# A change to a kernel

A Trainium2 kernel in raw Bass. Each change is traced through the code before it is run; then its result is given, and at the end why.

## The inputs

The reference program's inputs, by name, type and shape:

~~~text
x: float32 [4, 256, 256]
itok_BxS_13_99985: int32 [4, 256]
ctx_2048: float32 [4, 256, 256]
itok_BxS_0_1023: int32 [4, 256]
mask_BxSx4224_bf0: bool [4, 256, 528]
L0_ffn_gate_w: float32 [256, 768]
L0_ffn_up_w: float32 [256, 768]
L0_ffn_down_w: float32 [768, 256]
L0_ffn_gate_scale: float32 [768]
L0_ffn_up_scale: float32 [768]
L0_ffn_down_scale: float32 [256]
L1_ffn_w1: float32 [704, 256]
L1_ffn_w2: float32 [256, 704]
L1_ffn_w3: float32 [704, 256]
L2_xattn_wq: float32 [256, 256]
L2_xattn_wk: float32 [256, 256]
L2_xattn_wv: float32 [256, 256]
L2_xattn_wo: float32 [256, 256]
L2_ffn_gate_w: float32 [1024, 256]
L2_ffn_gate_b: float32 [1024]
L2_ffn_val_w: float32 [1024, 256]
L2_ffn_val_b: float32 [1024]
L2_ffn_out_w: float32 [256, 1024]
L2_ffn_out_b: float32 [256]
L3_xattn_W_kvc: float32 [256, 64]
L3_xattn_W_dq: float32 [256, 96]
L3_xattn_W_uq: float32 [96, 2048]
L3_xattn_W_qr: float32 [96, 1024]
L3_xattn_W_uk: float32 [64, 2048]
L3_xattn_W_kr: float32 [64, 64]
L3_xattn_W_uv: float32 [64, 2048]
L3_xattn_W_o: float32 [2048, 256]
L3_ffn_gate_w: float32 [256, 64]
L3_ffn_gate_proj_w: float32 [64, 256, 96]
L3_ffn_up_proj_w: float32 [64, 256, 96]
L3_ffn_down_proj_w: float32 [64, 96, 256]
~~~

## The kernel

This version passes the check below. Parts that the changes do not touch are left out, as marked.

~~~python
from contextlib import ExitStack
import numpy as np
import concourse.bass as bass
from concourse import mybir
F32 = mybir.dt.float32
F32R = mybir.dt.float32r
BF16 = mybir.dt.bfloat16
F16 = mybir.dt.float16
FP8 = mybir.dt.float8e4
I32 = mybir.dt.int32
U32 = mybir.dt.uint32
ALU = mybir.AluOpType
ACT = mybir.ActivationFunctionType
AX = mybir.AxisListType
P = 128
# ... lines 16 to 18 left out
MAGIC = 12582912.0
HALF = 1536.0
MAGIC_HALF = MAGIC + 0x6600
FAR = -float(2.0 ** 100)
E7 = 64
CAP = 192
FIRST, LAST = 4, 62
LOWS = 5
ROW = 288
S8, W8, BASE = D, D + 8, D + 16
# ... lines 29 to 34 stand in the diff
WN = (("w1", 1408, 704 * 256), ("w3", 1408, 704 * 256), ("w2", 1536, 704 * 256), ("g2", 2048, 1 << 18),
      ("v2", 2048, 1 << 18), ("o2", 2048, 1 << 18))
def expert(n):
    shift = FIRST + E7 - LAST
    return n if n < FIRST else n + shift - FIRST if n < LAST else n - LAST + FIRST
class Count:
    def __init__(self, sem, base):
        self.sem, self.base = sem, base
    def at(self, n):
        return self.sem, self.base + n
# ... lines 45 to 59 left out
        self.nc, self.at = nc, at
# ... lines 61 to 73 left out
def memory(nc, ctx, m):
# ... lines 75 to 82 left out
    m.ident, m.ones, m.before = [a(n, [P, P]) for n in ("ident", "ones", "before")]
# ... lines 84 to 139 left out
    m.su2, m.ri2 = [[a(f"{n}2{i}", [P, 2, 4]) for i in range(2)] for n in ("su", "ri")]
# ... lines 141 to 179 left out
    a.at = al.at
# ... lines 181 to 204 left out
    m.p6n = [a(f"p6n{i}", [P, 4, 128]) for i in range(5)]
    m.mn6n, m.su6n, m.ri6n = [[a(f"{n}6n{i}", [P, 4]) for i in range(5)] for n in ("mn", "su", "ri")]
# ... lines 207 to 214 left out
    m.mn6, m.su6, m.ri6 = [[a(f"{n}6{i}", [P, 2]) for i in range(5)] for n in ("mn", "su", "ri")]
# ... lines 216 to 298 left out
    T.matmul(out, lh, rh, start=first, stop=False, **kw)
    T.matmul(out, lh, rl, start=False, stop=False, **kw)
    return T.matmul(out, ll, rh, start=False, stop=last, **kw)
def low_half(a, n):
    return a.bitcast(BF16).rearrange("p (n two) -> p n two", two=2)[:, 0:n, 0]
class Norm:
    def __init__(self, nc, m, sig, turned=True, rows=None, width=1.0, shifted=0, late=False):
# ... lines 306 to 313 left out
        V, m = self.nc.vector, self.m
# ... lines 315 to 319 left out
        V, m = self.nc.vector, self.m
# ... lines 321 to 323 left out
    def gpsimd_rstd(self, g):
        G, m = self.nc.gpsimd, self.m
        p = slice(2 * g, 2 * g + 2)
        G.wait_ge(*self.var.at(g + 1))
        G.tensor_tensor(m.rs[:, p], m.ve[:, p], m.neghalf[:], ALU.pow).then_inc(self.rstd.sem, 1)
    def vector_apply(self, g):
        V, m = self.nc.vector, self.m
# ... lines 331 to 359 left out
        T, m = self.nc.tensor, self.m
# ... lines 361 to 368 left out
    def scalar_high(self, g):
        A, m = self.nc.scalar, self.m
        A.wait_ge(*self.tr.at(g + 1))
        A.copy(m.HTh[:, :, 256 * g:256 * g + 256],
               m.B[g % 2][:].rearrange("p (c n) -> p c n", c=2)).then_inc(self.hth.sem, 1)
    def vector_low(self, g):
        V, m = self.nc.vector, self.m
        w = slice(256 * g, 256 * g + 256)
        V.wait_ge(*self.hth.at(g + 1))
        V.tensor_tensor(m.HTl[:, :, w], m.B[g % 2][:].rearrange("p (c n) -> p c n", c=2),
                        m.HTh[:, :, w].bitcast(F32), ALU.subtract).then_inc(self.htl.sem, 1)
    def vector_rest(self, x):
        self.vector_stats(7, x(7))
        self.vector_var(3)
        self.vector_low(2)
        self.vector_apply(3)
    def gpsimd(self):
        for g in range(4):
            self.gpsimd_rstd(g)
def begin(nc, io, m, sig):
# ... lines 389 to 395 left out
    def sync():
# ... lines 397 to 412 left out
        for e in range(expert(FIRST), E7, 8):
            n = min(8, E7 - e)
            S.dma_start(m.buf_in[e * CAP:(e + n) * CAP, :].rearrange("(p r) n -> p r n", r=2 * n),
                        m.zt[0:96, :].unsqueeze(1).to_broadcast([96, 2 * n, ROW])).then_inc(m.zeroed.sem, 16)
# ... lines 417 to 439 left out
def l0x(nc, io, m, sig):
    T, V, A, G, B = nc.tensor, nc.vector, nc.scalar, nc.gpsimd, m.B
    norm = m.norm = Norm(nc, m, sig, shifted=4, late=True)
# ... lines 443 to 447 left out
    ge, em, few = sig("segment", 4), sig("token_masks", 4), sig("places", 7)
# ... lines 449 to 451 left out
    upc, gatec, hidc, hidch, hidcl, downc = [sig(n, 2) for n in (
        "scores", "exps", "masked", "heads_hi", "heads_lo", "heads")]
# ... lines 454 to 459 left out
    def tensor_ranks():
# ... lines 461 to 464 left out
        T.matmul(B[7][:, 32:32 + 3 * NT], m.tot24[:].to_broadcast([3 * NT, P]), m.before[0:3 * NT, 0:3 * NT],
                 start=False, stop=True)
        T.matmul(B[7][:, 64:64 + 3 * NT], m.tot24[:].to_broadcast([3 * NT, P]), m.before[0:3 * NT, 1:1 + 3 * NT],
# ... lines 468 to 484 left out
    def tensor_up(n):
        T.wait_ge(*norm.htl.at(2 * n + 2))
        T.wait_ge(*m.ctl.at(1))
        for f in range(2):
            for c in range(2):
                i = mm3(T, B[2 + 2 * n + f][:], m.CTh[:, 3, c, f * 128:f * 128 + 128],
                        m.CTl[:, 3, c, f * 128:f * 128 + 128], m.HTh[:, c, n * 512:n * 512 + 512],
                        m.HTl[:, c, n * 512:n * 512 + 512], c == 0, c == 1)
            i.then_inc(up.sem, 1)
# ... lines 494 to 517 left out
    def tensor_down(n):
        T.wait_ge(*hidl.at(2 * n + 2))
        if n == 0:
            T.wait_ge(*norm.htl.at(4))
        for j in range(2):
            b = 4 * n + j
            for i2 in range(2):
                q = (2 * j + i2) * 128
                for f in range(2):
                    i = mm3(T, B[b][:, i2 * 256:i2 * 256 + 256], m.u0h[n][:, f, q:q + 128], m.u0l[n][:, f, q:q + 128],
                            m.CTh[:, 3, f, :], m.CTl[:, 3, f, :], f == 0, f == 1)
            i.then_inc(down.sem, 1)
# ... lines 530 to 534 left out
        for t in range(4 * n, 4 * n + 4):
            i = T.matmul(spread_bank(t), m.pickT[:, t, :], m.yc[2][:], start=True, stop=True)
            if t % 2:
                i.then_inc(spread.sem, 1)
    def tensor():
        T.wait_ge(*m.const.at(14))
        tensor_ranks()
        norm.tensor_turn(0)
        norm.tensor_turn(1)
        norm.tensor_turn(2)
# ... lines 545 to 558 stand in the diff
        nxt.tensor_turn(0)
        nxt.tensor_turn(1)
        m.l0f_up(0)
        T.wait_ge(*x.at(12))
    def scalar_context(k):
        if k == 0:
            A.wait_ge(*m.ld_ctxT3.at(16))
        if k == 1:
            A.wait_ge(*m.ld_ctxT.at(16))
        A.copy(m.CTh[:, order[k]], m.CT[:, order[k]]).then_inc(m.cth.sem, 1)
    def scalar_gate(n):
        for f in range(2):
            A.wait_ge(*up.at(2 * n + f + 1))
            if n:
                A.wait_ge(*hid.at(f + 1))
            A.activation(m.sl[f][:], B[2 + 2 * n + f][:], ACT.Silu).then_inc(gate.sem, 1)
    def scalar_high(n):
        for f in range(2):
            A.wait_ge(*hid.at(2 * n + f + 1))
            A.copy(m.u0h[n][:, f, :], m.u0[n][:, f, :]).then_inc(hidh.sem, 1)
# ... lines 579 to 594 left out
    def scalar():
        scalar_context(0)
        norm.scalar_high(0)
        norm.scalar_high(1)
        norm.scalar_apply(2)
        norm.scalar_apply(3)
        norm.scalar_high(2)
        norm.scalar_high(3)
        for k in range(1, 4):
            scalar_context(k)
# ... lines 605 to 619 stand in the diff
        nxt.scalar_high(1)
    def vector_masks():
        V.wait_ge(*m.ld_ids.at(16))
        V.tensor_copy(m.idf[:], m.ids[:]).then_inc(ge.sem, 1)
        V.wait_ge(*ge.at(1))
        for k in range(3):
            V.tensor_scalar(m.ge[:, k, :], m.idf[:], 3125.0 * (k + 1), None, ALU.is_ge).then_inc(ge.sem, 1)
        V.wait_ge(*ge.at(4))
        V.tensor_scalar(m.em[:, 0, :], m.ge[:, 0, :], -1.0, 1.0, ALU.mult, ALU.add).then_inc(em.sem, 1)
# ... lines 629 to 642 left out
    def vector_owners():
        ends = B[7][:, 64:64 + 3 * NT].rearrange("p (e t) -> p e t", t=NT)[:, :, NT - 1]
        V.tensor_scalar(m.under[:], ends, m.own[:, 0:1], None, ALU.is_gt).then_inc(few.sem, 1)
        V.tensor_scalar(m.bad[:, 2, :], B[7][:, 63 + 3 * NT:64 + 3 * NT].to_broadcast([P, NT]), float(FEW), BAD, ALU.is_gt,
# ... lines 647 to 653 left out
    def vector_hidden(n):
        for f in range(2):
            V.wait_ge(*gate.at(2 * n + f + 1))
            V.tensor_tensor(m.u0[n][:, f, :], B[2 + 2 * n + f][:], m.sl[f][:], ALU.mult).then_inc(hid.sem, 1)
# ... lines 658 to 691 left out
    def vector():
# ... lines 693 to 702 left out
        norm.vector_apply(1)
        norm.vector_low(0)
        vector_stats(6)
        vector_stats(7)
        norm.vector_low(1)
        vector_owners()
        norm.vector_low(2)
        norm.vector_low(3)
        V.wait_ge(*rowh.at(1))
# ... lines 712 to 723 stand in the diff
        vector_add(0)
        vector_add_few(0)
        vector_next(0)
        vector_add_few(1)
        vector_next(1)
        nxt.vector_apply(0)
        nxt.vector_apply(1)
        vector_add(1)
        nxt.vector_low(0)
        nxt.vector_low(1)
# ... lines 734 to 745 left out
    def gpsimd():
        norm.gpsimd_rstd(0)
        gpsimd_context(0)
        norm.gpsimd_rstd(1)
        norm.gpsimd_rstd(2)
        norm.gpsimd_shift(2)
        norm.gpsimd_rstd(3)
# ... lines 753 to 760 left out
        nxt.gpsimd_rstd(0)
        nxt.gpsimd_rstd(1)
    m.l0x_over = x.at(16)
    return {"tensor": tensor, "scalar": scalar, "vector": vector, "gpsimd": gpsimd}
def l0x_wide(nc, io, m, sig):
    T, V, A, G, B = nc.tensor, nc.vector, nc.scalar, nc.gpsimd, m.B
    norm = m.norm = Norm(nc, m, sig)
# ... lines 768 to 776 left out
    def tensor_up(k):
        n, e = divmod(k, 4)
        if e == 0:
            T.wait_ge(*norm.htl.at(2 * n + 2))
        if n == 0:
            T.wait_ge(*m.ctl.at(e + 1))
        for f in range(2):
            b = bank(k, f)
            for c in range(2):
                i = mm3(T, B[b][:], m.CTh[:, e, c, f * 128:f * 128 + 128], m.CTl[:, e, c, f * 128:f * 128 + 128],
                        m.HTh[:, c, n * 512:n * 512 + 512], m.HTl[:, c, n * 512:n * 512 + 512], c == 0, c == 1)
            i.then_inc(up.sem, 1)
    def tensor_down(k):
        n, e = divmod(k, 4)
        T.wait_ge(*hidl.at(2 * k + 2))
        for j in range(2):
            b = (0, 1, 6, 7)[(2 * k + j) % 4]
            if k == 0:
                T.wait_ge(*norm.htl.at(3 + j))
            if k == 6:
                T.wait_ge(*nxt.htl.at(1 + j))
            for i2 in range(2):
                q = (2 * j + i2) * 128
                for f in range(2):
                    i = mm3(T, B[b][:, i2 * 256:i2 * 256 + 256], m.u0h[k % 2][:, f, q:q + 128],
                            m.u0l[k % 2][:, f, q:q + 128], m.CTh[:, e, f, :], m.CTl[:, e, f, :], f == 0, f == 1)
            i.then_inc(down.sem, 1)
# ... lines 804 to 874 left out
    def vector():
# ... lines 876 to 881 left out
        norm.vector_low(0)
        vector_context(0)
        norm.vector_low(1)
# ... lines 885 to 890 left out
        for k in range(9):
# ... lines 892 to 899 left out
            if k == 7:
                nxt.vector_low(0)
                nxt.vector_low(1)
# ... lines 903 to 907 left out
            if k == 0:
                norm.vector_low(2)
                norm.vector_low(3)
# ... lines 911 to 922 left out
    def gpsimd():
        norm.gpsimd()
        for k in range(8):
# ... lines 926 to 929 left out
            if k == 5:
                nxt.gpsimd_rstd(0)
                nxt.gpsimd_rstd(1)
    m.l0x_over = hidl.at(16)
    return {"tensor": tensor, "scalar": scalar, "vector": vector, "gpsimd": gpsimd}
def l0f(nc, io, m, sig):
    T, V, A, G, S, B = nc.tensor, nc.vector, nc.scalar, nc.gpsimd, nc.sync, m.B
    norm = m.next_norm
# ... lines 938 to 940 left out
    m.norm = norm
# ... lines 942 to 947 left out
    before = m.l0x_over
# ... lines 949 to 963 left out
    def tensor_up(k):
        n, i6 = divmod(k, 6)
        bg, bu = 2 + 2 * (k % 2), 3 + 2 * (k % 2)
        if i6 == 0:
            T.wait_ge(*norm.htl.at(2 * n + 2))
        if k == 0:
            T.wait_ge(*m.w0r.at(3))
        if k >= 2:
            T.wait_ge(*hid.at(k - 1))
        c6 = slice(i6 * 128, i6 * 128 + 128)
        w = slice(n * 512, n * 512 + 512)
        for bank, wt in ((bg, gwv), (bu, uwv)):
            T.matmul(B[bank][:], wt[:, 0, c6], m.HTh[:, 0, w], start=True, stop=False)
            T.matmul(B[bank][:], wt[:, 0, c6], m.HTl[:, 0, w], start=False, stop=False)
            T.matmul(B[bank][:], wt[:, 1, c6], m.HTh[:, 1, w], start=False, stop=False)
            i = T.matmul(B[bank][:], wt[:, 1, c6], m.HTl[:, 1, w], start=False, stop=True)
        i.then_inc(up.sem, 1)
    def tensor_down(q):
        n, f = divmod(q, 6)
        T.wait_ge(*hidl.at(q + 1))
        if q == 0:
            T.wait_ge(*norm.htl.at(4))
        if q == 6:
            T.wait_ge(*scaled.at(4))
        for i in range(4):
            c = slice(i * 128, i * 128 + 128)
            T.matmul(B[down_bank[i]][:, 0:256], m.hh[:, q % 4, c], dwv[:, f, :], start=(f == 0), stop=False)
            r = T.matmul(B[down_bank[i]][:, 0:256], m.hl[:, q % 4, c], dwv[:, f, :], start=False, stop=(f == 5))
            if f == 5:
                r.then_inc(down.sem, 1)
        if f < 5:
            r.then_inc(part.sem, 1)
# ... lines 996 to 1026 left out
    def vector():
        V.wait_ge(*m.ld_scale.at(48))
        for k in range(12):
            if k < 2:
                norm.vector_apply(k + 2)
            if 2 <= k < 4:
                norm.vector_low(k)
# ... lines 1034 to 1053 left out
    def gpsimd():
        norm.gpsimd_rstd(2)
        norm.gpsimd_rstd(3)
        for k in range(12):
# ... lines 1058 to 1070 left out
            if k == 11:
                nxt.gpsimd_rstd(0)
                nxt.gpsimd_rstd(1)
    m.gpsimd_add, m.l0f_up = gpsimd_add, tensor_up
    return {"tensor": tensor, "scalar": scalar, "vector": vector, "gpsimd": gpsimd, "sync": sync}
def l1x(nc, io, m, sig):
    T, V, A, G, S, B = nc.tensor, nc.vector, nc.scalar, nc.gpsimd, nc.sync, m.B
    norm, prev = m.next_norm, m.xfinal
# ... lines 1079 to 1082 left out
    sc, nm, ex, tr = [sig(n, 32) for n in ("scores", "neg_max", "exps", "probs_T")]
    pt = sig("probs_T_sbuf", 32)
    pv, ri, rb, att = [sig(n, NT) for n in ("heads", "recip", "recip_sbuf", "heads_normed")]
# ... lines 1086 to 1150 left out
    def tensor_score(k):
# ... lines 1152 to 1158 left out
        else:
            T.wait_ge(*ex.at(2 * k - 2))
# ... lines 1161 to 1169 left out
    def tensor_turn(k):
        t, heads = pair(k)
        for i in heads:
            T.wait_ge(*ex.at(2 * k + i % 2 + 1))
# ... lines 1174 to 1180 left out
    def tensor_out(t):
        T.wait_ge(*pt.at(4 * t + 4))
        T.wait_ge(*ri.at(t + 1))
# ... lines 1184 to 1190 left out
        for mc in range(2):
            for i in range(4):
                ins = T.matmul(B[6][32 * i:32 * i + 32, 256 + 128 * mc:384 + 128 * mc],
                               m.ri2[t % 2][:, mc, i:i + 1].to_broadcast([P, 32]), m.ident[:], start=True, stop=True,
# ... lines 1195 to 1211 left out
    def scalar():
        ffn = m.ahead[704]
        for k in range(20):
# ... lines 1215 to 1232 left out
            for i in heads:
# ... lines 1234 to 1238 left out
                a.then_inc(ex.sem, 1)
# ... lines 1240 to 1246 left out
    def vector():
        ffn = m.ahead[704]
        for k in range(20):
# ... lines 1250 to 1258 left out
            if 2 <= k < 18 and k % 2 == 0:
                t = k // 2 - 1
                V.wait_ge(*ex.at(4 * t + 4))
                V.reciprocal(m.ri2[t % 2][:], m.su2[t % 2][:]).then_inc(ri.sem, 1)
# ... lines 1263 to 1300 left out
    def gpsimd():
        for k in range(20):
# ... lines 1303 to 1305 left out
            if k in (2, 3):
                norm.gpsimd_rstd(k)
# ... lines 1308 to 1317 left out
            if k in (9, 13, 17):
                nxt.gpsimd_rstd((k - 9) // 4)
# ... lines 1320 to 1323 left out
def bitffn(nc, io, m, sig, f, hid, names, kidx, missing, bias, beside):
    T, V, A, G, S, B = nc.tensor, nc.vector, nc.scalar, nc.gpsimd, nc.sync, m.B
    nh, nk = hid // 2, (hid + 127) // 128
    norm, prev = m.next_norm, m.xfinal
# ... lines 1328 to 1344 left out
    def tensor_up(t, halves=(0, 1)):
        T.wait_ge(*xqt.at(t + 1))
        if t == 0:
            T.wait_ge(*m.wq.at(6))
        if bias:
            T.wait_ge(*xr.at(t + 1))
        for c2 in halves:
            bg, bu = 2 + 2 * c2, 3 + 2 * c2
            w = slice(c2 * nh, c2 * nh + nh)
            if t:
                T.wait_ge(*hd.at(2 * (t - 1) + c2 + 1))
            for i, (bank, wt) in enumerate(((bg, wg), (bu, wu))):
                T.matmul(B[bank][:, 0:nh], f.xqt[t % 2][:, 0, :], wt[:, 0, w], start=True, stop=False)
                r = T.matmul(B[bank][:, 0:nh], f.xqt[t % 2][:, 1, :], wt[:, 1, w], start=False, stop=not bias)
                if bias:
                    r = T.matmul(B[bank][:, 0:nh], f.xr[t % 2][:], m.b9[:, i * hid + w.start:i * hid + w.stop],
                                 start=False, stop=True)
            r.then_inc(up.sem, 1)
# ... lines 1363 to 1387 left out
    def tensor_down(t):
        T.wait_ge(*hqt.at(t + 1))
        if t == 0 and bias:
            T.wait_ge(*m.latents_read)
        if t:
            T.wait_ge(*x.at(t))
        for c in range(nk):
            k = min(128, hid - 128 * c)
            i = T.matmul(B[7][:, 0:D], f.hqt[t % 2][0:k, c, :], wd[0:k, c, :], start=(c == 0), stop=(c == nk - 1))
        i.then_inc(dm.sem, 1)
# ... lines 1398 to 1413 left out
    def scalar_gate(t):
        if t % 2 == 0:
            A.wait_ge(*dg.at(t // 2 + 1))
        for c2 in range(2):
            A.wait_ge(*up.at(2 * t + c2 + 1))
            A.activation(f.sg[c2][:], B[2 + 2 * c2][:, 0:nh], ACT.Silu, scale=f.dg[:, t:t + 1]).then_inc(gate.sem, 1)
# ... lines 1420 to 1493 left out
    def vector():
# ... lines 1495 to 1498 left out
        for k in range(3, NT + 5):
# ... lines 1500 to 1511 left out
            if k in (10, 12):
                nxt.vector_low((k - 10) // 2)
# ... lines 1514 to 1517 left out
    def gpsimd_scales(t):
# ... lines 1519 to 1524 left out
        if bias:
            G.wait_ge(*rc.at(p + 1))
            for i, r in enumerate((f.rc, f.r1, f.r2)):
                G.tensor_copy(f.r9[:, w, 3 * i:3 * i + 3], r[:, w].unsqueeze(2).to_broadcast([P, 2, 3])).then_inc(
# ... lines 1529 to 1540 left out
    def gpsimd():
        norm.gpsimd_rstd(3)
        if bias:
            G.wait_ge(*m.biasld.at(48))
        for k in range(3, NT + 5):
# ... lines 1546 to 1551 left out
            if k in (7, 9, 11):
                nxt.gpsimd_rstd((k - 7) // 2)
# ... lines 1554 to 1562 left out
def l2x(nc, io, m, sig):
    T, V, A, G, S, B = nc.tensor, nc.vector, nc.scalar, nc.gpsimd, nc.sync, m.B
    norm, prev = m.next_norm, m.xfinal
# ... lines 1566 to 1569 left out
    sc, nm, bi, ex, ri, tr = [sig(n, NT) for n in ("scores", "neg_max", "exp_bias", "exps", "recip", "probs_T")]
# ... lines 1571 to 1628 left out
    def tensor_turn(k):
        b = 2 + k % 2
        T.wait_ge(*ex.at(k + 1))
# ... lines 1632 to 1680 left out
    def scalar():
# ... lines 1682 to 1688 left out
        for k in range(NT + 3):
# ... lines 1690 to 1699 left out
            if k < NT:
                A.wait_ge(*bi.at(k + 1))
                A.activation(m.p4[k % 2][:], B[k % 2][:], ACT.Exp, bias=m.bi4[:, k:k + 1], scale=SC4,
                             accum_out=m.su4[:, k:k + 1]).then_inc(ex.sem, 1)
# ... lines 1704 to 1713 left out
    def vector():
        ffn = m.ahead[1024]
        norm.vector_rest(prev)
        for i, src, hi, lo in projected():
            if i == 2:
                norm.vector_low(3)
            V.wait_ge(*pjh.at(i + 1))
            V.tensor_tensor(lo, src, hi.bitcast(F32), ALU.subtract).then_inc(pjl.sem, 1)
        for k in range(NT + 3):
# ... lines 1723 to 1732 left out
            if 1 <= k < NT + 1:
                q = k - 1
                g, j = divmod(q, 2)
                V.wait_ge(*ex.at(q + 1))
                V.reciprocal(m.ri4[:, q:q + 1], m.su4[:, q:q + 1]).then_inc(ri.sem, 1)
# ... lines 1738 to 1749 left out
            if k >= 4 and k % 2 == 0:
                g = k // 2 - 2
                V.wait_ge(*ri.at(2 * g + 2))
# ... lines 1753 to 1760 left out
    def gpsimd():
        ffn = m.ahead[1024]
        norm.gpsimd_rstd(3)
        m.gpsimd_weights()
        nxt.gpsimd_rstd(0)
        ffn.gpsimd_scales(0)
        nxt.gpsimd_rstd(1)
        ffn.gpsimd_scales(2)
        nxt.gpsimd_rstd(2)
# ... lines 1770 to 1785 left out
class Segments:
# ... lines 1787 to 1790 left out
    def vector(self):
        V, m, seg = self.nc.vector, self.m, self.seg
# ... lines 1793 to 1797 left out
        V.tensor_scalar(m.bad[:, 0, :], m.segf[:], 4.0 - (NEAR - 1), BAD, ALU.is_lt, ALU.mult).then_inc(seg.sem, 1)
        V.tensor_scalar(m.bad[:, 1, :], m.segf[:], 4.0, BAD, ALU.is_gt, ALU.mult).then_inc(seg.sem, 1)
def keys(nc, io, m, sig):
    T, V, A, G, S, B = nc.tensor, nc.vector, nc.scalar, nc.gpsimd, nc.sync, m.B
# ... lines 1802 to 1811 left out
    near = slice(0, NEAR)
# ... lines 1813 to 1824 left out
    def tensor(k):
# ... lines 1826 to 1837 left out
        if k == 9:
            T.wait_ge(*turned.at(2))
            for t in range(4):
                i = T.transpose(B[1][:, t * 64:t * 64 + 64], m.KL[low, t * NEAR:t * NEAR + NEAR], m.ident[low, low])
# ... lines 1842 to 1864 left out
    def vector(k):
        if k == 3:
            seg.vector()
        if k in (6, 7):
# ... lines 1869 to 1871 left out
            V.tensor_tensor(m.tk[k - 6][:].rearrange("p (a n) -> p a n", a=4),
                            B[1][:].rearrange("p (a n) -> p a n", a=4),
                            (m.cosk, m.sint)[k - 6][:, near].unsqueeze(1).broadcast_to([P, 4, NEAR]),
# ... lines 1875 to 1893 left out
def keys_wide(nc, io, m, sig):
    T, V, A, G, S, B = nc.tensor, nc.vector, nc.scalar, nc.gpsimd, nc.sync, m.B
# ... lines 1896 to 1905 left out
    cosk2 = m.cosk[:].unsqueeze(1).broadcast_to([P, 2, 256])
    sint2 = m.sint[:].unsqueeze(1).broadcast_to([P, 2, 256])
# ... lines 1908 to 2021 left out
def l3p(nc, io, m, sig):
    T, V, A, G, B = nc.tensor, nc.vector, nc.scalar, nc.gpsimd, m.B
    norm, prev = m.next_norm, m.xfinal
    m.norm = norm
# ... lines 2026 to 2101 left out
    def vector():
# ... lines 2103 to 2108 left out
        norm.vector_low(2)
        norm.vector_low(3)
# ... lines 2111 to 2115 left out
    def gpsimd():
        norm.gpsimd_rstd(3)
# ... lines 2118 to 2120 left out
def l3p_wide(nc, io, m, sig):
    T, V, A, G, B = nc.tensor, nc.vector, nc.scalar, nc.gpsimd, m.B
    norm, prev = m.next_norm, m.xfinal
    m.norm = norm
# ... lines 2125 to 2205 left out
    def vector():
# ... lines 2207 to 2212 left out
        norm.vector_low(2)
        norm.vector_low(3)
# ... lines 2215 to 2219 left out
        m.first_query["vector_low"]()
# ... lines 2221 to 2224 left out
    def gpsimd():
        norm.gpsimd_rstd(3)
# ... lines 2227 to 2229 left out
def l3x(nc, io, m, sig):
    T, V, A, G, B = nc.tensor, nc.vector, nc.scalar, nc.gpsimd, m.B
    prev_norm = m.norm
    x = m.x = sig("x", NT)
    done = m.xfinal = lambda t: x.at(t + 1)
    m.next_norm = Norm(nc, m, sig, rows=m.row7[:, :, 0:D])
    r, w7 = m.router, m.weights = Router(nc, io, m, sig), Weights(nc, io, m, sig)
    done = m.xfinal
    bank = B[5]
    m.cleared = sig("rows_cleared", 16 * 8)
    qp, qs, qf, qa = [sig(n, 32) for n in ("q_heads", "q_sin", "q_cos", "q_rope")]
    qlat, qlh = sig("qkv", 32), sig("qkv_hi", 32)
    sc, mn, ri, tr, pt, pn = [sig(n, c) for n, c in (
        ("scores", 32), ("masked", 64), ("recip", 32), ("probs_T", 32), ("probs_T_sbuf", 32), ("probs_p", 32))]
    ex = sig("exps", 64)
# ... lines 2245 to 2251 stand in the diff
    def sync():
        S = nc.sync
        S.wait_ge(*m.qcl_done.at(2))
        r.sync()
        for e in range(FIRST):
            w7.sync_load(e)
        for i in range(8):
            S.dma_start(m.buf_out[1024 * i:1024 * i + 1024, :].rearrange("(p r) n -> p r n", r=8),
                        m.zt[:, 0:D].unsqueeze(1).to_broadcast([P, 8, D])).then_inc(m.cleared.sem, 16)
# ... lines 2261 to 2276 left out
    def tensor_score(k):
        w = slice(k // 8 * NEAR, k // 8 * NEAR + NEAR)
# ... lines 2279 to 2281 left out
            T.wait_ge(*m.keys_done)
            T.wait_ge(*m.joined.at(4))
        else:
            T.wait_ge(*mn.at(2 * k))
        for h in range(2):
            c = slice(h * 128, h * 128 + 128)
            for j, K in enumerate((m.KR, m.KL)):
                for s in range(2):
                    r = slice(64 * s, 64 * s + 64)
                    i = T.matmul(B[2 + s][:, c], m.Q6[k % 2][r, j, c], K[r, w], start=(j == 0), stop=(j == 1))
        i.then_inc(sc.sem, 1)
    def tensor_turn(k):
        T.wait_ge(*pn.at(k + 1))
        if k >= 1:
            T.wait_ge(*pt.at(k))
        for i in range(4):
            r = T.transpose(B[4][:, i * 128:i * 128 + 128], m.p6n[k % 5][:, i, :], m.ident[:])
        r.then_inc(tr.sem, 1)
    def tensor_out(k):
        T.wait_ge(*pt.at(k + 1))
        if k == 0:
            T.wait_ge(*m.rows_done.at(1))
        else:
            T.wait_ge(*oh.at(k))
        for s in range(2):
# ... lines 2307 to 2318 left out
    def tensor():
        for k in range(74):
            if 0 < k < 64 and k % 2 == 0:
                tensor_query(k // 2)
            if 8 <= k < 72 and k % 2 == 0:
                tensor_turn(k // 2 - 4)
            if 3 <= k < 67 and k % 2:
                tensor_score((k - 3) // 2)
            if 9 <= k < 73 and k % 2:
                tensor_out((k - 9) // 2)
            if k >= 11 and k % 2:
# ... lines 2330 to 2342 stand in the diff
        A.copy(m.Q6[q % 2][:, 1, :], B[1][:, 0:256]).then_inc(qlh.sem, 1)
    def scalar_exp(q, s):
        A.wait_ge(*mn.at(2 * q + s + 1))
        for i in (2 * s, 2 * s + 1):
            a = A.activation(m.p6n[q % 5][:, i, :], m.sc6n[q % 3][:, i, :], ACT.Exp, bias=m.mn6n[q % 5][:, i:i + 1],
                             scale=-1.0, accum_out=m.su6n[q % 5][:, i:i + 1])
        a.then_inc(ex.sem, 1)
    def scalar():
        for k in range(74):
            if 3 <= k < 67:
                scalar_exp((k - 3) // 2, (k - 3) % 2)
            if 0 < k < 64 and k % 2 == 0:
                scalar_query(k // 2)
            if 8 <= k < 72 and k % 2 == 0:
                q = k // 2 - 4
                A.wait_ge(*tr.at(q + 1))
                A.copy(m.pt6n[q % 3][:].rearrange("p s n -> p (s n)"), B[4][:]).then_inc(pt.sem, 1)
            if 9 <= k < 73 and k % 2:
                q = (k - 9) // 2
                A.wait_ge(*pv.at(q + 1))
# ... lines 2363 to 2373 stand in the diff
    def vector_query(q):
        j = q % 2
        rope = m.Q6[j][:, 0, :]
        V.wait_ge(*qp.at(q + 1))
        V.tensor_tensor(m.qs6[j][:], B[0][:, 256:512], m.sint[:], ALU.mult).then_inc(qs.sem, 1)
        V.tensor_tensor(rope, B[0][:, 0:256], m.cosa[:], ALU.mult).then_inc(qf.sem, 1)
        V.wait_ge(*qf.at(q + 1))
        V.tensor_tensor(rope, rope, m.qs6[j][:], ALU.add).then_inc(qa.sem, 1)
    m.first_query = {"tensor": lambda: tensor_query(0), "scalar": lambda: scalar_query(0),
                     "vector": lambda: vector_query(0)}
    def vector_masked(q):
        V.wait_ge(*sc.at(q + 1))
        for s in range(2):
            for h in range(2):
                v = V.tensor_tensor_reduce(
                    out=m.sc6n[q % 3][:, 2 * s + h, :], in0=B[2 + s][:, h * 128:h * 128 + 128],
                    in1=m.nm6[:, 2 * (q // 8) + h, 0:NEAR], scale=-SC6, scalar=3.0e38, op0=ALU.add, op1=ALU.min,
                    accum_out=m.mn6n[q % 5][:, 2 * s + h:2 * s + h + 1])
            v.then_inc(mn.sem, 1)
    def vector():
        for k in range(74):
            if k == 3:
                m.vector_window()
                V.wait_ge(*m.window.at(1))
            if 5 <= k < 69 and k % 2:
# ... lines 2399 to 2404 stand in the diff
                vector_masked((k - 3) // 2)
            if k >= 26:
# ... lines 2407 to 2425 stand in the diff
                V.wait_ge(*y.at(8 * g + 8))
                for h in range(2):
                    t = 2 * g + h
                    V.tensor_tensor(m.X[:, t, :], B[7][:, h * 256:h * 256 + 256], m.X[:, t, :],
                                    ALU.add).then_inc(x.sem, 1)
# ... lines 2431 to 2437 stand in the diff
                    p = m.p6n[q % 5][:, i, :]
                    a = G.tensor_scalar(p, p, m.ri6n[q % 5][:, i:i + 1], 1.0, ALU.mult, ALU.mult)
                a.then_inc(pn.sem, 1)
            if k in (13, 17, 21, 25):
                w7.gpsimd_low(k // 4 - 3)
            if k == 24:
# ... lines 2444 to 2455 stand in the diff
    prev_norm = m.norm
    x = m.x = sig("x", NT)
    done = m.xfinal = lambda t: x.at(t + 1)
    m.next_norm = Norm(nc, m, sig, rows=m.row7[:, :, 0:D])
    r, w7 = m.router, m.weights = Router(nc, io, m, sig), Weights(nc, io, m, sig)
    done = m.xfinal
    bank = B[0]
    m.cleared = sig("rows_cleared", 16 * 8)
    qp, qs, qf, qa, qrh, qrl = [sig(n, 32) for n in ("q_heads", "q_sin", "q_cos", "q_rope", "q_hi", "q_lo")]
    qlat, qlh, qll = [sig(n, 32) for n in ("qkv", "qkv_hi", "qkv_lo")]
    sc = sig("scores", 32)
    mn, ex, ri, tr, pt = [sig(n, 64) for n in ("masked", "exps", "recip", "probs_T", "probs_T_sbuf")]
    pn = sig("probs_p", 64)
# ... lines 2469 to 2471 left out
    m.scatter_steps = 5
    def routing(k):
        g = (k - 26) // 16
        return g, k - 25 - 16 * g
    def sync():
# ... lines 2477 to 2481 left out
        for i in range(8):
            S.dma_start(m.buf_out[1024 * i:1024 * i + 1024, :].rearrange("(p r) n -> p r n", r=8),
                        m.zt[:, 0:D].unsqueeze(1).to_broadcast([P, 8, D])).then_inc(m.cleared.sem, 16)
    def tensor_query(k):
# ... lines 2486 to 2493 left out
        if k >= 14:
            g, ago = routing(2 * k - 1)
# ... lines 2496 to 2529 left out
    def tensor_turn(k2):
        b, j = 4 + k2 % 2, k2 % 5
        T.wait_ge(*pn.at(k2 + 1))
# ... lines 2533 to 2561 left out
    def tensor():
        for k in range(74):
# ... lines 2564 to 2573 left out
            if k >= 26:
                g, ago = routing(k)
# ... lines 2576 to 2588 left out
    def scalar():
        for k in range(74):
# ... lines 2591 to 2596 left out
            if 3 <= k < 67:
# ... lines 2598 to 2603 left out
                a.then_inc(ex.sem, 1)
# ... lines 2605 to 2610 left out
            if k >= 26:
                g, ago = routing(k)
# ... lines 2613 to 2633 left out
    m.first_query = {"tensor": lambda: tensor_query(0), "scalar": lambda: scalar_query(0),
                     "vector": lambda: vector_query(0), "vector_low": lambda: vector_query_low(0)}
# ... lines 2636 to 2643 left out
    def vector():
        for k in range(74):
# ... lines 2646 to 2648 left out
            if k >= 26:
                g, ago = routing(k)
# ... lines 2651 to 2661 left out
            if 4 <= k < 68:
                j = (k - 4) % 5
                V.wait_ge(*ex.at(k - 3))
                V.reciprocal(m.ri6[j][:], m.su6[j][:]).then_inc(ri.sem, 1)
# ... lines 2666 to 2671 left out
            if k >= 26:
                g, ago = routing(k)
# ... lines 2674 to 2677 left out
                if ago in (9, 11):
                    r.vector_own(2 * g + (ago - 9) // 2)
                if ago in (10, 12):
                    r.vector_row_weights(2 * g + (ago - 10) // 2)
                if ago == 14:
                    r.vector_weights(g)
                if ago == 13:
                    r.vector_low(g)
# ... lines 2686 to 2692 left out
    def gpsimd():
        r.gpsimd_small()
        for k in range(74):
            if 4 <= k < 68:
                j = (k - 4) % 5
                G.wait_ge(*ri.at(k - 3))
# ... lines 2699 to 2701 left out
                i.then_inc(pn.sem, 1)
# ... lines 2703 to 2706 left out
            if k >= 26:
                g, ago = routing(k)
                if ago == 1:
                    r.norm.gpsimd_rstd(g)
                if ago >= 11 and k < 73:
                    r.gpsimd_scatters(g, ago - 11)
                elif g and ago < 11:
                    r.gpsimd_scatters(g - 1, ago + 5)
    return {"tensor": tensor, "scalar": scalar, "vector": vector, "gpsimd": gpsimd, "sync": sync}
class Weights:
# ... lines 2717 to 2736 left out
    def scalar_high(self, e):
        A, m = self.nc.scalar, self.m
        A.wait_ge(*self.ld[e % 8].at(16 * (e // 8 + 1)))
        A.copy(self.high(e)[:], self.whole(e)).then_inc(self.hi.sem, 1)
    def vector_low(self, e):
        V = self.nc.vector
        V.wait_ge(*self.hi.at(e + 1))
        V.tensor_tensor(self.low(e)[:], self.whole(e), self.high(e)[:].bitcast(F32),
                        ALU.subtract).then_inc(self.lo_v.sem, 1)
# ... lines 2746 to 2750 left out
class Router:
    def __init__(self, nc, io, m, sig):
        self.nc, self.io, self.m = nc, io, m
        self.norm = m.next_norm
# ... lines 2755 to 2762 left out
        self.ng, self.ex, self.wt = sig("neg_top", 4), sig("exps_router", 8), sig("router_weights", 12)
        self.rw = sig("row_weights", 48)
        self.places = sig("places", 5)
# ... lines 2766 to 2773 left out
    def gpsimd_places(self):
        G, m, c = self.nc.gpsimd, self.m, self.places
        G.tensor_copy(m.row7[:, :, BASE:ROW], m.place[:].unsqueeze(2).to_broadcast([P, NT, ROW - BASE])).then_inc(
# ... lines 2777 to 2788 left out
        T, m = self.nc.tensor, self.m
# ... lines 2790 to 2800 left out
    def scalar_high(self, g):
        A, m = self.nc.scalar, self.m
        w = slice(256 * g, 256 * g + 256)
        A.wait_ge(*self.ht32.at(g + 1))
        A.copy(m.HTh[:, :, w], m.hT32[:, :, w]).then_inc(self.norm.hth.sem, 1)
    def vector_low(self, g):
        V, m = self.nc.vector, self.m
        w = slice(256 * g, 256 * g + 256)
        V.wait_ge(*self.norm.hth.at(g + 1))
        V.tensor_tensor(m.HTl[:, :, w], m.hT32[:, :, w], m.HTh[:, :, w].bitcast(F32), ALU.subtract).then_inc(
            self.norm.htl.sem, 1)
    def tensor_logits(self, g, bank):
        T, m = self.nc.tensor, self.m
# ... lines 2814 to 2823 left out
        V, m, p = self.nc.vector, self.m, slice(2 * g, 2 * g + 2)
# ... lines 2825 to 2837 left out
        T, m = self.nc.tensor, self.m
# ... lines 2839 to 2850 left out
        T, m = self.nc.tensor, self.m
# ... lines 2852 to 2859 left out
        V, m, p = self.nc.vector, self.m, slice(2 * g, 2 * g + 2)
# ... lines 2861 to 2869 left out
        V, m, c = self.nc.vector, self.m, self.si
# ... lines 2871 to 2883 left out
    def gpsimd_scatter(self, g, i):
# ... lines 2885 to 2888 left out
        if i == 0:
            G.wait_ge(*self.si.at(7 * g + 7))
            if g == 0:
                G.wait_ge(*self.places.at(5))
# ... lines 2893 to 2897 left out
    def gpsimd_scatters(self, g, step):
        for i in range(min(16, step * 5 // 4), min(16, (step + 1) * 5 // 4)):
            self.gpsimd_scatter(g, i)
    def scalar_exps(self, g):
        A, m = self.nc.scalar, self.m
        A.wait_ge(*self.ng.at(g + 1))
        for t in (2 * g, 2 * g + 1):
            A.activation(m.ex7[:, t % 4, :], m.lo7[:, t, :], ACT.Exp, bias=m.ng7[:, t:t + 1]).then_inc(self.ex.sem, 1)
    def vector_own(self, t):
        V, m = self.nc.vector, self.m
        eq = m.eq7[t % 2]
        if t % 2 == 0:
            V.wait_ge(*self.ex.at(t + 2))
        V.wait_ge(*self.s8.at(t + 1))
        V.tensor_tensor(eq[:], m.sl7[:, t, :].unsqueeze(1).to_broadcast([P, 8, E7]),
                        m.s87[:, t, :].unsqueeze(2).to_broadcast([P, 8, E7]), ALU.is_equal).then_inc(self.rw.sem, 1)
        V.wait_ge(*self.rw.at(6 * t + 1))
        V.tensor_tensor(eq[:], eq[:], m.ex7[:, t % 4, :].unsqueeze(1).to_broadcast([P, 8, E7]),
                        ALU.mult).then_inc(self.rw.sem, 1)
    def vector_row_weights(self, t):
        V, m = self.nc.vector, self.m
        w = m.row7[:, t, W8:BASE]
        V.wait_ge(*self.rw.at(6 * t + 2))
        V.reduce_sum(w, m.eq7[t % 2][:], AX.X).then_inc(self.rw.sem, 1)
        V.wait_ge(*self.rw.at(6 * t + 3))
        V.reduce_sum(m.sm7[:, t:t + 1], w, AX.X).then_inc(self.rw.sem, 1)
        V.wait_ge(*self.rw.at(6 * t + 4))
        V.reciprocal(m.r7[:, t:t + 1], m.sm7[:, t:t + 1]).then_inc(self.rw.sem, 1)
        V.wait_ge(*self.rw.at(6 * t + 5))
        V.tensor_scalar(w, w, m.r7[:, t:t + 1], None, ALU.mult).then_inc(self.rw.sem, 1)
    def vector_weights(self, g):
        V, m, p = self.nc.vector, self.m, slice(2 * g, 2 * g + 2)
# ... lines 2930 to 2937 left out
        V, m = self.nc.vector, self.m
# ... lines 2939 to 2942 left out
class Dense:
    def __init__(self, nc, m, sig, runs, others=0):
# ... lines 2945 to 2952 left out
    def tensor_up(self, i, e, n, part, at=None):
        T, m = self.nc.tensor, self.m
        if part == 0:
            T.wait_ge(*m.weights.low_done(e))
        w = slice(n * 512, n * 512 + 512)
        wh, wl = m.weights.high(e), m.weights.low(e)
        for c in range(2):
            col = slice(192 * part + 96 * c, 192 * part + 96 * c + 96)
            r = mm3(T, m.B[self.up_banks(i)[part]][0:96, :], wh[:, col], wl[:, col], m.HTh[:, c, w], m.HTl[:, c, w],
                    c == 0, c == 1)
        if part:
            r.then_inc(self.up.sem, 1)
# ... lines 2965 to 2967 left out
    def scalar_gate(self, i, at):
        A, m, n = self.nc.scalar, self.m, i % 2
        A.wait_ge(*self.up.at(at + 1))
        A.activation(m.sg7[n][:], m.B[self.up_banks(i)[0]][0:96, :], ACT.Silu).then_inc(self.gate.sem, 1)
    def scalar_high(self, i, at):
        A, m, n = self.nc.scalar, self.m, i % 2
        A.wait_ge(*self.hid.at(at + 1))
        A.copy(m.h7h[n][:], m.h7[n][:]).then_inc(self.hidh.sem, 1)
    def vector(self, i, at):
        self.vector_hidden(i, at)
        self.vector_low(i, at)
    def vector_hidden(self, i, at):
        V, m, n = self.nc.vector, self.m, i % 2
        V.wait_ge(*self.gate.at(at + 1))
        V.tensor_tensor(m.h7[n][:], m.B[self.up_banks(i)[1]][0:96, :], m.sg7[n][:], ALU.mult).then_inc(self.hid.sem, 1)
    def vector_low(self, i, at):
        V, m, n = self.nc.vector, self.m, i % 2
        V.wait_ge(*self.hidh.at(at + 1))
        V.tensor_tensor(m.h7l[n][:], m.h7[n][:], m.h7h[n][:].bitcast(F32), ALU.subtract).then_inc(self.hidl.sem, 1)
    def tensor_down(self, i, e, at, bank_free):
        T, m, n = self.nc.tensor, self.m, i % 2
        wh, wl = m.weights.high(e), m.weights.low(e)
        T.wait_ge(*self.hidl.at(at + 1))
        for j in range(2):
            if bank_free[j]:
                T.wait_ge(*bank_free[j])
            for i2 in range(2):
                c = slice((2 * j + i2) * 128, (2 * j + i2) * 128 + 128)
                r = mm3(T, m.B[self.down_bank(i, j)][:, i2 * 256:i2 * 256 + 256], m.h7h[n][:, c], m.h7l[n][:, c],
                        wh[0:96, 384:640], wl[0:96, 384:640], True, True)
            r.then_inc(self.down.sem, 1)
    def vector_add(self, i, e, n, downs, x, before):
        V, m = self.nc.vector, self.m
# ... lines 3001 to 3008 left out
def head(nc, io, m, sig):
    T, V, A, G, S, B = nc.tensor, nc.vector, nc.scalar, nc.gpsimd, nc.sync, m.B
    r, w7, prev, norm = m.router, m.weights, m.xfinal, m.next_norm
# ... lines 3012 to 3063 left out
    def vector():
        r.vector_stats(3, prev)
        r.norm.vector_apply(3)
        for i in range(nd + 1):
            if i < nd:
                dense.vector_hidden(i, i)
            if i == 1:
                r.vector_slots(3, bank)
                r.vector_own(6)
                r.vector_row_weights(6)
            if i < nd:
                dense.vector_low(i, i)
            if i == 0:
                r.vector_mask(3, bank)
            if i == 2:
                r.vector_own(7)
                r.vector_row_weights(7)
                r.vector_low(3)
# ... lines 3082 to 3090 left out
            if 3 <= i < 3 + LOWS:
                w7.vector_low(FIRST + i - 3)
    def gpsimd():
        r.norm.gpsimd_rstd(3)
        for step in range(m.scatter_steps, 13):
            r.gpsimd_scatters(2, step)
# ... lines 3097 to 3099 left out
def few(nc, io, m, sig):
    T, V, A, G, S, B = nc.tensor, nc.vector, nc.scalar, nc.gpsimd, nc.sync, m.B
# ... lines 3102 to 3168 left out
    def tensor_up(s):
        e, j, own = FIRST + s, s // 2, slice(s % 2 * CAP, s % 2 * CAP + CAP)
        wh, wl = w7.high(e), w7.low(e)
        T.wait_ge(*w7.low_done(e))
        T.wait_ge(*xl.at(2 * j + 2))
        if s >= 2:
            T.wait_ge(*hid.at(s - 1))
        for o in range(2):
            for c in range(2):
                col = slice(192 * o + 96 * c, 192 * o + 96 * c + 96)
                r = mm3(T, B[2 + s % 2][0:96, o * CAP:o * CAP + CAP], wh[:, col], wl[:, col],
                        m.x7h[j % 3][:, c, own], m.x7l[j % 3][:, c, own], c == 0, c == 1)
        r.then_inc(up.sem, 1)
    def out_bank(q):
        return B[4 + q % 4][:, 0:D]
    def tensor_down(s):
        e, q = FIRST + s, 3 * (s // 2) + s % 2
        wh, wl = w7.high(e), w7.low(e)
        n, w = part(s)
        T.wait_ge(*hidl.at(s + 1))
        if s >= 2:
            T.wait_ge(*ye.at(q - 2))
        else:
            T.wait_ge(*gap.at(6))
        for i in range(2):
            c = slice(s % 2 * 256 + i * 128, s % 2 * 256 + i * 128 + 128)
            shared = s % 2 != i
            d = mm3(T, out_bank(q + i), m.h7h[n][:, c], m.h7l[n][:, c], wh[0:96, 384:640], wl[0:96, 384:640],
                    not shared or i == 1, not shared or i == 0, skip_group_check=True)
        d.then_inc(down.sem, 1)
# ... lines 3199 to 3229 left out
    def scalar_gate(s):
        n, w = part(s)
        A.wait_ge(*up.at(s + 1))
        A.activation(m.sg7[s % 3][:, 0:CAP], B[2 + s % 2][0:96, 0:CAP], ACT.Silu).then_inc(gate.sem, 1)
# ... lines 3234 to 3272 left out
    def vector_low(s):
        n, w = part(s)
        V.wait_ge(*hidh.at(s + 1))
        V.tensor_tensor(m.h7l[n][:, w], m.h7[n][:, w], m.h7h[n][:, w].bitcast(F32), ALU.subtract).then_inc(hidl.sem, 1)
    def vector_meta(n):
        b, step = divmod(n, 4)
        n = min(2, ns // 2 - 2 * b)
        at = slice(2 * b % NX, 2 * b % NX + n)
# ... lines 3281 to 3283 left out
        if step == 0:
            V.wait_ge(*xt.at(4 * b + 2 * n))
            V.tensor_tensor(o, m.xe7[:, at, :, S8:W8].rearrange("p e r j -> p (e r) j"),
                            m.my7[:, 2 * b:2 * b + n, :].rearrange("p e r -> p (e r)").unsqueeze(2).to_broadcast(
                                [P, 3 * n, 8]), ALU.is_equal).then_inc(meta.sem, 1)
        if step == 1:
# ... lines 3290 to 3292 left out
            V.tensor_tensor(v[:, 1], o, m.rank7[:].unsqueeze(1).to_broadcast([P, 3 * n, 8]),
# ... lines 3294 to 3315 left out
    def vector():
        V.wait_ge(*prev.at(8 * FIRST))
        for k in range(ns + 10):
            if 5 <= k < ns + 5:
                vector_turn(k - 5)
            if k >= 10:
                vector_low(k - 10)
# ... lines 3323 to 3325 left out
            if FIRST + LOWS <= e < E7:
                w7.vector_low(e)
# ... lines 3328 to 3381 left out
def every(nc, io, m, sig):
    T, V, A, G, S = nc.tensor, nc.vector, nc.scalar, nc.gpsimd, nc.sync
# ... lines 3384 to 3409 left out
    def vector():
        V.wait_ge(*prev.at(8 * FIRST))
        for e in range(FIRST + LOWS, FIRST + 8):
            w7.vector_low(e)
        for k in range(runs + 1):
            if k < runs:
                dense.vector(k, k)
            if k % 2 and FIRST + 8 + k // 2 < E7:
                w7.vector_low(FIRST + 8 + k // 2)
# ... lines 3419 to 3427 left out
    m, sig = Mem(), Signals(nc, ctx)
# ... lines 3429 to 3438 left out
    sig.value = {name: value.get(name, 0) for name in sig.sems}
# ... lines 3440 to 3551 left out
~~~

## The check

Each version is built for the chip and then run in the instruction-level simulator with its race detector on. The run must end, and the outputs must be finite and agree with the reference within bounds. A version can fail by a data race, a semaphore race, a deadlock, NaN or inf, wrong values, a read of memory that it has not written, or a refusal by the build. The simulator fills memory that was never written with NaN and refuses most reads of bytes that still belong to an earlier tile.

## Change 1, to the kernel above

~~~diff
--- before.py
+++ after.py
@@ -29,6 +29,7 @@
 NONE = 8 * 1024
 NEAR, BAD = 128, 1024.0
 FEW = 128
+OWN = 28
 RSC = float(1.0 / np.sqrt(np.float32(32)))
 SC4 = 1.0 / 16.0
 SC6 = float(np.float32(1.0) / np.sqrt(np.float32(192)))
@@ -545,14 +546,14 @@
         norm.tensor_turn(3)
         tensor_rows()
         tensor_up(0)
+        tensor_up(1)
         tensor_pick_turn(0)
         tensor_up_few(0)
         tensor_up_few(1)
         tensor_pick_turn(1)
-        tensor_up(1)
+        tensor_down(0)
         tensor_down_few(0)
         tensor_down_few(1)
-        tensor_down(0)
         tensor_spread(0)
         tensor_down(1)
         tensor_spread(1)
@@ -605,15 +606,15 @@
         A.wait_ge(*rows.at(1))
         A.copy(m.xch[:], B[6][:, 0:2 * FEW].rearrange("p (c n) -> p c n", c=2)).then_inc(rowh.sem, 1)
         scalar_gate(0)
+        scalar_high(0)
+        scalar_gate(1)
         scalar_pick(0)
-        scalar_high(0)
         scalar_gate_few(0)
+        scalar_high(1)
         scalar_gate_few(1)
         scalar_high_few(0)
         scalar_high_few(1)
         scalar_pick(1)
-        scalar_gate(1)
-        scalar_high(1)
         for k in range(3):
             scalar_w0(k)
         nxt.scalar_high(0)
@@ -712,12 +713,12 @@
         V.tensor_tensor(m.xcl[:], B[6][:, 0:2 * FEW].rearrange("p (c n) -> p c n", c=2), m.xch[:].bitcast(F32),
                         ALU.subtract).then_inc(rowl.sem, 1)
         vector_hidden(0)
+        vector_hidden(1)
         vector_w0(0)
         vector_hidden_few(0)
         vector_hidden_few(1)
         vector_low_few(0)
         vector_low_few(1)
-        vector_hidden(1)
         vector_w0(1)
         vector_w0(2)
         vector_out_few()
@@ -2245,7 +2246,7 @@
     pv, oh, y = [sig(n, 32) for n in ("heads", "heads_hi", "heads_out")]
     m.heads_read = oh.at(32)
     m.queries_done, m.y_done = qlat.at(32), y.at(32)
-    m.scatter_steps = 4
+    m.scatter_steps = 5
     def routing(k):
         g = (k - 26) // 16
         return g, k - 25 - 16 * g
@@ -2330,13 +2331,13 @@
                 tensor_y((k - 11) // 2)
             if k >= 26:
                 g, ago = routing(k)
-                if g == 0 and ago == 5:
+                if g == 0 and ago == 4:
                     T.wait_ge(*m.joined.at(4))
-                if ago == 5:
+                if ago == 4:
                     r.tensor_turn(g, bank)
-                if ago == 7:
+                if ago == 6:
                     r.tensor_logits(g, bank)
-                if ago == 9:
+                if ago == 8:
                     r.tensor_count(g, bank)
     def scalar_query(q):
         A.wait_ge(*qlat.at(q + 1))
@@ -2363,11 +2364,11 @@
                 A.copy(m.op6[q % 2][:], B[6][:, 0:256]).then_inc(oh.sem, 1)
             if k >= 26:
                 g, ago = routing(k)
-                if ago == 6:
+                if ago == 5:
                     r.scalar_turned(g, bank)
-                if ago == 9:
+                if ago == 8:
                     r.scalar_exps(g)
-                if ago == 11:
+                if ago == 10:
                     r.scalar_high(g)
             if k in (12, 16, 20, 24):
                 w7.scalar_high(k // 4 - 3)
@@ -2399,6 +2400,11 @@
                 q = (k - 5) // 2
                 V.wait_ge(*ex.at(2 * q + 2))
                 V.reciprocal(m.ri6n[q % 5][:], m.su6n[q % 5][:]).then_inc(ri.sem, 1)
+                if q >= OWN:
+                    V.wait_ge(*ri.at(q + 1))
+                    p = m.p6n[q % 5]
+                    V.tensor_tensor(p[:], p[:], m.ri6n[q % 5][:].unsqueeze(2).to_broadcast([P, 4, NEAR]),
+                                    ALU.mult).then_inc(pn.sem, 1)
             if 0 < k < 64 and k % 2 == 0:
                 vector_query(k // 2)
             if 3 <= k < 67 and k % 2:
@@ -2407,19 +2413,19 @@
                 g, ago = routing(k)
                 if ago == 1:
                     r.vector_stats(g, done)
-                if ago == 3:
+                if ago == 2:
                     r.norm.vector_apply(g)
-                if ago == 8:
+                if ago == 7:
                     r.vector_mask(g, bank)
-                if ago == 10:
+                if ago == 9:
                     r.vector_slots(g, bank)
+                if ago in (10, 12):
+                    r.vector_own(2 * g + (ago - 10) // 2)
                 if ago in (11, 13):
-                    r.vector_own(2 * g + (ago - 11) // 2)
-                if ago in (12, 14):
-                    r.vector_row_weights(2 * g + (ago - 12) // 2)
+                    r.vector_row_weights(2 * g + (ago - 11) // 2)
+                if ago == 14:
+                    r.vector_low(g)
                 if ago == 15:
-                    r.vector_low(g)
-                if ago == 16:
                     r.vector_weights(g)
             if k >= 11 and k % 2 and (k - 11) // 2 % 8 == 7:
                 g = (k - 11) // 16
@@ -2431,7 +2437,11 @@
     def gpsimd():
         r.gpsimd_small()
         for k in range(74):
-            if 5 <= k < 69 and k % 2:
+            if k >= 26:
+                g, ago = routing(k)
+                if ago == 2:
+                    r.norm.gpsimd_rstd(g)
+            if 5 <= k < 5 + 2 * OWN and k % 2:
                 q = (k - 5) // 2
                 G.wait_ge(*ri.at(q + 1))
                 for i in range(4):
@@ -2444,12 +2454,10 @@
                 r.gpsimd_places()
             if k >= 26:
                 g, ago = routing(k)
-                if ago == 2:
-                    r.norm.gpsimd_rstd(g)
-                if ago >= 13:
-                    r.gpsimd_scatters(g, ago - 13)
+                if ago >= 12:
+                    r.gpsimd_scatters(g, ago - 12)
                 elif g:
-                    r.gpsimd_scatters(g - 1, ago + 3)
+                    r.gpsimd_scatters(g - 1, ago + 4)
     return {"tensor": tensor, "scalar": scalar, "vector": vector, "gpsimd": gpsimd, "sync": sync}
 def l3x_wide(nc, io, m, sig):
     T, V, A, G, B = nc.tensor, nc.vector, nc.scalar, nc.gpsimd, m.B
~~~

### Trace

1. Hunks in order.
 - Constants: `OWN = 28` is added.
 - `l0x.tensor`: `tensor_up(1)` (B[4], B[5], `up`) and `tensor_down(0)` (B[0], B[1], `down`) move earlier.
 - `l0x.scalar`: `scalar_high(0)`, `scalar_gate(1)` and `scalar_high(1)` move earlier (`m.sl`, `m.u0h`).
 - `l0x.vector`: `vector_hidden(1)` moves earlier (`m.u0[1]`, `hid`).
 - `l3x`: `scatter_steps` goes from 4 to 5.
 - `l3x.tensor`: router turn, logits and count run one step earlier (B[5]).
 - `l3x.scalar`: router turned, exps and high run one step earlier.
 - `l3x.vector`, first part: for q >= 28 VectorE scales `m.p6n[q % 5]` itself and increments `pn`.
 - `l3x.vector`, second part: router pieces run one step earlier.
 - `l3x.gpsimd`: `gpsimd_rstd(g)` moves to the top of the trip, and the scaling block runs only for k < 61.
 - `l3x.gpsimd`, tail: scatters start at ago 12.

2. `l0x`: can the new orders lock? TensorE issues up(0), up(1). `tensor_up(1)` waits `norm.htl.at(4)`, and `vector_low(3)` precedes `V.wait_ge(*rowh.at(1))`. ScalarE runs gate(0) (up 1, 2), high(0) (hid 1, 2), then gate(1) (up 3, 4 and hid 1, 2). VectorE runs hidden(0) after gate 1, 2 and hidden(1) after gate 3, 4. Each wait points to earlier work, so no cycle is visible. Reuse of `m.sl[f]` is closed by `if n: A.wait_ge(*hid.at(f + 1))`. The counts in `hid` and `gate` keep the order n = 0, then n = 1 on each engine.

3. `l0x` banks: up(1) writes B[4], B[5]; down(0) writes B[0], B[1] after `hidl.at(2)` and `norm.htl.at(4)`. The bodies of the `few` helpers and the engine that writes `hidl` are left out, so no bank conflict can be shown or excluded there.

4. Scatter steps: ago 12..16 give `ago - 12` = 0..4; the next group with ago 1..11 gives `ago + 4` = 5..15. For g = 2 the last trip is k = 73, ago = 73 - 25 - 32 = 16, step 4. `head` continues with `range(m.scatter_steps, 13)` = 5..12. Nothing is skipped or doubled. `min(16, step * 5 // 4)` ends the work at step 12, so later steps are empty.

5. Router order inside a group: stats ago 1, rstd and apply ago 2, turn 4, turned 5, logits 6, mask 7, exps and count 8, slots 9, own 10 and 12, row weights 11 and 13, low 14, weights 15. `scalar_exps` waits `ng`, `vector_own` waits `ex` and `s8`, and `vector_low` waits `hth`, whose producer `scalar_high` stands at ago 10. With g = 2, weights come at k = 72, inside the 74 trips. Could apply at ago 2 lock against rstd in the same trip? GpSimdE's earlier work needs `ri` from trips VectorE has already issued, and the variance comes from ago 1; no cycle.

6. The new operand: `V.tensor_tensor(p[:], p[:], m.ri6n[...].unsqueeze(2).to_broadcast([P, 4, NEAR]), ALU.mult)`. `p6n` is [P, 4, 128] and `ri6n` is [P, 4], giving [P, 4, 128] with NEAR = 128. All are SBUF and legal. VectorE reads its own reciprocal right away; `V.wait_ge(*ri.at(q + 1))` closes that, which is needed because the Trainium skill says back-to-back VectorE operations can read stale data without a semaphore. `ex.at(2 * q + 2)` orders ScalarE's writes of `p6n`.

7. Counting `pn`: GpSimdE increments once per q for q = 0..27 (k = 5..59), VectorE once per q for q = 28..31 (k = 61, 63, 65, 67). The total is 32, matching the tensor waits `pn.at(1)`..`pn.at(32)`. The total is right, so no hang comes from it. It does mean one semaphore now has two incrementing engines.

8. Can VectorE's q = 28 increment land before GpSimdE's q = 27 increment? The two engines run independently. On GpSimdE, trip k = 59 is g = (59 - 26) // 16 = 2, ago = 59 - 25 - 32 = 2. It runs `r.norm.gpsimd_rstd(2)` first and then the four multiplies for q = 27 with `.then_inc(pn.sem, 1)`.

9. VectorE's path to q = 28: k = 58 stats(2), k = 59 reciprocal 27, masked 28 and `r.norm.vector_apply(2)`, k = 60 `vector_query(30)`, k = 61 `ex.at(58)`, reciprocal, `ri.at(29)`, multiply, `pn`. The link to GpSimdE through rstd reaches at most the rstd instruction, which is issued before the q = 27 multiplies. It can order q = 26 (k = 57) ahead, not q = 27.

10. Does `ex.at(58)` bring an order instead? It is `scalar_exp(28, 1)` at k = 60, which waits `mn.at(58)` from VectorE. ScalarE's last probs wait before it is at k = 58: q = 25, `tr.at(26)`, that is `pn.at(26)`. The wait `tr.at(27)` comes later in trip 60.

11. Does `qp.at(31)` bring one? `tensor_query(30)` is at the start of TensorE's trip 60; the last turn before it is `tensor_turn(25)` at k = 58 with `pn.at(26)`. The body of `tensor_query` is left out, but everything TensorE issued earlier needs only `pn` 26. VectorE's `y.at(24)` at k = 57 reaches less far. So nothing printed puts GpSimdE's q = 27 increment before VectorE's first.

12. The waiting side: `tensor_turn(27)` at k = 62 waits `T.wait_ge(*pn.at(28))`. With GpSimdE at 27 (q = 0..26) and VectorE's q = 28 landed, `pn` is 28 although q = 27 may still be running. TensorE would then transpose `m.p6n[2]` (27 % 5) while GpSimdE writes it. The same wait is meant for GpSimdE's 28th increment, yet VectorE's can meet it.

13. Is there a later saving wait on TensorE before turn(27)? `tensor_score(29)` waits `mn.at(58)`, and `tensor_out(26)` waits `pt.at(27)`, which goes back to `pn.at(27)`. Neither covers q = 27. The next wait, `pn.at(29)`, has the same weakness: VectorE's q = 29 follows `ex.at(60)`, which lies behind `tr.at(27)`.

14. Weighing. The `l0x` reorder and the scatter renumbering close on the printed lines, apart from hidden banks. The fault met first is that `pn` takes increments from GpSimdE and VectorE with no order between q = 27 and q = 28. The ambiguous wait is present whatever the timing, while an actual overlap on `p6n[2]` depends on timing. The forecast is a semaphore race on `probs_p`, with a data race on `p6n` as its consequence.

Verdict before the run: it fails with a semaphore race (chance of passing: 12 in 100).

### Result

The version failed with a semaphore race.

~~~text
SemaphoreRace: PE (I-4595) waits for semaphore $230 probs_p >= 28, which can be met by Pool (I-1239) (incremented it to 28) and also by DVE (I-7719) (incremented it to 29): on hardware the wait may pass after either.
~~~

## Trying a fix

Step 12 found this: `tensor_turn(27)` waits for `probs_p` >= 28, Pool's q = 27 supplies 28, and DVE's q = 28 increment, recorded as 29, is unordered with it. VectorE must wait for count 28 before its first own increment.

~~~diff
--- before.py
+++ after.py
@@ -2402,4 +2402,5 @@
                 V.reciprocal(m.ri6n[q % 5][:], m.su6n[q % 5][:]).then_inc(ri.sem, 1)
                 if q >= OWN:
+                    V.wait_ge(*pn.at(q))
                     V.wait_ge(*ri.at(q + 1))
                     p = m.p6n[q % 5]
~~~

At q = 28 VectorE waits for GpSimdE's 28 increments, so its own comes after them; later waits count VectorE's own work. The total stays 32. GpSimdE's q = 27 scaling needs `ri` 28, issued by VectorE at k = 59, before the new wait at k = 61, so no cycle appears. The left-out scatter waits and `l0x` helper bodies could still hide a second fault, but the printed orders make that the smaller risk. Chance of passing: 87 in 100.

The patched version passed the check.

The run confirms that `V.wait_ge(*pn.at(q))` removes the race and that the version ends with right values; it was not run on a chip. The patch cures the fault. At q = 29 to 31 the same line waits for VectorE's own previous increment, more than the handover needs. It gives up the overlap of VectorE's k = 61 work from that line on with GpSimdE's q = 27 scaling. No printed line shows another such handover.

## Why change 1 failed

The rule is that, where every increment is 1 as on `pn`, an increment which a wait did not count is safe only if it is ordered after that wait or after the increments that the wait counted. The message applies it, and the Trainium skill's architecture page says that the engines run in parallel and synchronize only through semaphores. Before the change GpSimdE made all 32 increments of `pn` in its own order, so each count had one producer.

A chip could be harmed: TensorE could transpose `m.p6n[2]` while GpSimdE is still scaling q = 27. Not run.

The trace in hindsight. Steps 8 to 12 decided it, and they hold. The message bears them out.

Step 4 holds too: step 12 gives min(16, 15) = 15 to min(16, 16) = 16, the last scatter, and steps 13 to 15, which the loop reaches with `ago + 4`, are empty.

Steps 3 and 11 rested partly on left-out bodies, the `few` helpers and `tensor_query`, and said so. The patched version keeps the `l0x` reorder and the scatter renumbering, which settles step 3's doubt for the checker only; step 11's is settled by the message, which finds that either engine can meet the wait.

To carry over. When part of one engine's work moves to another engine but keeps its semaphore, a correct total is not enough. For each wait near the handover, check that every increment it does not count is ordered after that wait or after the increments that it counted. Ordering the first engine's last increment before the second engine's first, as the patch does, is one way to get this.
